# A change to a kernel

A Trainium2 kernel in Tile. Each change is traced through the code before it is run; then its result is given, and at the end why.

## The inputs

From the reference program:

~~~python
kernel_name = 'mk_gnn_resnorm_d4_gnn_r32_0a8a3d'
~~~

The reference program's inputs, by name, type and shape:

~~~text
x: float32 [3125, 256]
src: int32 [50000]
dst: int32 [50000]
edge_attr_10: float32 [50000, 10]
edge_attr_4: float32 [50000, 4]
L0_gnn_w_in: float32 [256, 256]
L0_gnn_b_in: float32 [256]
L0_gnn_ln1_g: float32 [2, 256]
L0_gnn_ln1_b: float32 [2, 256]
L0_gnn_ln2_g: float32 [2, 256]
L0_gnn_ln2_b: float32 [2, 256]
L0_gnn_wq: float32 [2, 256, 256]
L0_gnn_bq: float32 [2, 256]
L0_gnn_wk: float32 [2, 256, 256]
L0_gnn_bk: float32 [2, 256]
L0_gnn_wv: float32 [2, 256, 256]
L0_gnn_bv: float32 [2, 256]
L0_gnn_wo: float32 [2, 256, 256]
L0_gnn_bo: float32 [2, 256]
L0_gnn_w1: float32 [2, 256, 1024]
L0_gnn_b1: float32 [2, 1024]
L0_gnn_w2: float32 [2, 1024, 256]
L0_gnn_b2: float32 [2, 256]
L1_gnn_W: float32 [256, 64]
L1_gnn_Wl: float32 [4, 64]
L1_gnn_Wr: float32 [4, 64]
L1_gnn_b: float32 [64]
L2_gnn_W1: float32 [256, 256]
L2_gnn_b1: float32 [256]
L2_gnn_W2: float32 [256, 256]
L2_gnn_b2: float32 [256]
L2_gnn_a: float32 [1]
L3_gnn_w_00_0: float32 [64, 64]
L3_gnn_w_11_0: float32 [64, 64]
L3_gnn_w_01_1: float32 [64, 64]
L3_gnn_w_10_1: float32 [64, 64]
L3_gnn_fc_w1: float32 [10, 64]
L3_gnn_fc_w2: float32 [64, 1]
~~~

## The kernel

This version passes the check below. Parts that the changes do not touch are left out, as marked.

~~~python
import math
from contextlib import ExitStack
import concourse.bass as bass
import concourse.tile as tile
from concourse import mybir
# ... lines 6 to 11 stand in the diff
AX = mybir.AxisListType
PSUM = bass.MemoryType.PSUM
DRAM = bass.MemoryType.DRAM
P = 128
D = 256
N = 3125
NN = 25
NP = NN * P
E = 50000
NT = 391
EP = NT * P
G = 5
NC = 16
TC = 25
CE = TC * P
H = 8
DH = D // H
FF = 1024
LAYERS = 2
H1, D1 = 4, 64
ZROW = EP
BIG = 1.0e30
SILU_NORM = 1.679177
GROUPS = [(j, min(G, NT - j)) for j in range(0, NT, G)]
NODE_GROUPS = [(t, min(4, NN - t)) for t in range(0, NN, 4)]
# ... lines 37 to 61 stand in the diff
        self.nc.sync.dma_start(t, src)
        return t
    def weight(self, pool, w, name):
        t = pool.tile([P, w.shape[0] // P, w.shape[1]], F32, name=name)
        self.nc.sync.dma_start(t, w.rearrange("(k p) f -> p k f", p=P))
        return t
    def gather(self, out, table, idx):
        self.nc.gpsimd.indirect_dma_start(
            out=out, out_offset=None, in_=table,
            in_offset=bass.IndirectOffsetOnAxis(ap=idx, axis=0))
    def transposed(self, psum, sbuf, src, name):
        nc = self.nc
        tp = psum.tile([P, D // P, P], F32, name=name + "_p")
        for k in range(D // P):
            nc.tensor.transpose(tp[:, k, :], src[:, k * P:(k + 1) * P], self.ident)
        ts = sbuf.tile([P, D // P, P], F32, name=name)
        nc.scalar.copy(ts, tp)
        return ts
    def stats(self, sbuf, src, mv):
        nc = self.nc
        st = sbuf.tile([P, nc.vector.BN_STATS_DIM], F32, name="bn_st")
        nc.vector.bn_stats(st, src)
        nc.vector.bn_aggr(mv, st)
    def rstd(self, pool, mv, name):
        nc = self.nc
        r = pool.tile([P, NN], F32, name=name)
        nc.scalar.activation(r, mv[:, :, 1], AF.Sqrt, bias=self.eps)
        nc.vector.reciprocal(r, r)
        return r
    def normed(self, out, src, mv, r, t):
        self.nc.vector.tensor_scalar(out, src, mv[:, t, 0:1], r[:, t:t + 1],
                                     op0=ALU.subtract, op1=ALU.mult)
    def radial(self, wts):
        nc, tc, a = self.nc, self.tc, self.a
        B, F = 8, 64
        with tc.tile_pool(name="rad1", bufs=1) as cp, tc.tile_pool(name="rad", bufs=3) as sp, \
                tc.tile_pool(name="radp", bufs=2, space=PSUM) as pp:
            w1 = cp.tile([10, F], F32, name="fc1")
            nc.sync.dma_start(w1, a["L3_gnn_fc_w1"])
            w2 = self.bcast(cp, a["L3_gnn_fc_w2"], F, "fc2")
# ... lines 102 to 104 left out
            for j0 in range(0, NT, B):
# ... lines 106 to 108 left out
                hp = pp.tile([P, B, F], F32, name="rad_p")
# ... lines 110 to 117 left out
    def table_row(self, row, pos):
        nc, n = self.nc, pos.shape[-1]
        with self.tc.tile_pool(name="tr", bufs=1) as cp:
# ... lines 121 to 127 left out
    def sort(self, key_i, key_f, row_pool, tag):
# ... lines 129 to 131 left out
        with tc.tile_pool(name="so1", bufs=1) as cp:
            tri = cp.tile([P, P], F32, name="tri")
            nc.vector.tensor_scalar(tri, self.iota, self.part, None, op0=ALU.is_lt)
            lower = cp.tile([P, P], F32, name="lower")
# ... lines 136 to 138 left out
            ones = cp.tile([NHI, NLO], F32, name="ones")
# ... lines 140 to 142 left out
            with tc.tile_pool(name="dig", bufs=1) as dp:
# ... lines 144 to 155 left out
            first = cp.tile([NHI, NLO], F32, name="first")
            last = cp.tile([NHI, NLO], F32, name="last")
            with tc.tile_pool(name="soh", bufs=1, space=PSUM) as pq:
# ... lines 159 to 163 left out
                tot = cp.tile([NHI, 1], F32, name="tot")
# ... lines 165 to 167 left out
                base = cp.tile([NHI, 1], F32, name="base")
# ... lines 169 to 179 left out
            before = cp.tile([P, NT], F32, name="before")
# ... lines 181 to 185 left out
                run = sp.tile([NHI, B, NLO], F32, name="run")
# ... lines 187 to 195 left out
                    oht = sp.tile([NHI, B, P], F32, name="oht")
                    nc.scalar.copy(oht[:, :n, :], oht_p[:, :n, :])
                    nxt = sp.tile([NHI, B, NLO], F32, name="run") if j0 + B < NT else None
# ... lines 199 to 223 left out
    def permuted(self, row, pay, width, tag):
        nc, tc = self.nc, self.tc
        table = self.dram.tile([EP, width], F32, name="table_" + tag)
        group = "scatter_" + tag
        for j in range(NT):
            i = nc.gpsimd.indirect_dma_start(
                out=table, out_offset=bass.IndirectOffsetOnAxis(ap=row[:, j:j + 1], axis=0),
                in_=pay[:, j, :], in_offset=None)
            tc.declare_no_dep(i.ins, group=group, reason="a permutation writes each row once")
            tc.add_to_no_dep_group(group, i.ins)
        return table
# ... lines 235 to 237 left out
        o.rows = k.tile([P, NT, width], F32, name="rows_" + tag)
        nc.sync.dma_start(o.rows, table.rearrange("(p j) w -> p j w", p=P))
        o.key = o.rows[:, :, 0]
# ... lines 241 to 245 left out
        o.has = k.tile([P, NN], F32, name="has_" + tag)
        o.inv = k.tile([P, NN], F32, name="inv_" + tag)
        o.cont = k.tile([P, NN, LCH], F32, name="cont_" + tag)
        with self.tc.tile_pool(name="ord", bufs=1) as cp:
            deg = cp.tile([P, NN], F32, name="deg")
# ... lines 251 to 255 left out
            at = cp.tile([P, NN], F32, name="at")
# ... lines 257 to 276 left out
            base = cp.tile([P, NN], F32, name="base")
# ... lines 278 to 281 left out
    def sums_table(self, tag, width, fill=None):
        nc = self.nc
        table = self.dram.tile([EP + 1, width], F32, name="sums_" + tag)
        with self.tc.tile_pool(name="zr", bufs=1) as cp:
# ... lines 286 to 291 left out
    def edge_sums(self, o, table, width, load, mult, extra=None):
        nc, tc = self.nc, self.tc
        to = table[:EP, :].rearrange("(p j) f -> p j f", p=P)
        with tc.tile_pool(name="es", bufs=2) as sp, \
# ... lines 296 to 309 left out
                    acc = po.tile([P, 512], F32, name="acc")
# ... lines 311 to 315 left out
    def carries(self, pool, table, width):
        nc = self.nc
        last = pool.tile([P, LCH, width], F32, name="last")
        r0, full = (P - 1) * NT, (LCH - 1) * P
        nc.sync.dma_start(last[:, :LCH - 1, :],
                          table[r0:r0 + full, :width].rearrange("(c p) f -> p c f", p=P))
        nc.sync.dma_start(last[:LREST, LCH - 1, :], table[r0 + full:r0 + full + LREST, :width])
        return last
    def node_sums(self, o, table, last, t, out, width, sbuf, psum):
        nc = self.nc
        self.gather(out, table, o.end[:, t:t + 1])
        pick = sbuf.tile([P, LCH, P], F32, name="pick")
        nc.vector.tensor_tensor(pick, self.iota[:, None, :].to_broadcast([P, LCH, P]),
                                o.cont[:, t, :, None].to_broadcast([P, LCH, P]), op=ALU.is_equal)
        acc = psum.tile([P, width], F32, name="carry")
        for c in range(LCH):
            m = P if c < LCH - 1 else LREST
            nc.tensor.matmul(acc, pick[:m, c, :], last[:m, c, :], start=(c == 0), stop=(c == LCH - 1))
        nc.vector.tensor_add(out[:, :width], out[:, :width], acc)
    def chunk_keys(self, o):
        nc, tc = self.nc, self.tc
        rows = self.dram.tile([NC * TC, P], F32, name="key_rows")
        with tc.tile_pool(name="ck", bufs=1) as cp, tc.tile_pool(name="ckp", bufs=1, space=PSUM) as pp:
            kt = cp.tile([P, LCH, P], F32, name="kt")
            nc.vector.memset(kt[:, LCH - 1, :], float(NP - 1))
            kp = pp.tile([P, LCH, P], F32, name="kp")
# ... lines 342 to 351 left out
        with tc.tile_pool(name="mx", bufs=1) as cp, \
                tc.tile_pool(name="mxp", bufs=2, space=PSUM) as pp, \
                tc.tile_pool(name="mxq", bufs=1, space=PSUM) as pq:
            key = cp.tile([P, CE], F32, name="key")
# ... lines 356 to 359 left out
            pen = cp.tile([P, CE], F32, name="pen")
# ... lines 361 to 366 left out
                tp = pp.tile([P, 4, P], F32, name="tp")
# ... lines 368 to 398 left out
            row = cp.tile([1, 4, H, NC], F32, name="row")
# ... lines 400 to 416 left out
            far = cp.tile([P, 2], F32, name="far")
# ... lines 418 to 423 left out
                tp = pp.tile([P, 4, P], F32, name="tp")
# ... lines 425 to 432 left out
        with tc.tile_pool(name="qkv1", bufs=1) as cp, tc.tile_pool(name="qkv", bufs=2) as sp, \
                tc.tile_pool(name="qkvp", bufs=2, space=PSUM) as pp:
            wt = cp.tile([P, D // P, 3 * D], F32, name="wqkv")
            bt = cp.tile([P, 3 * D], F32, name="bqkv")
# ... lines 437 to 441 left out
            mv = cp.tile([P, NN, 2], F32, name="mv")
# ... lines 443 to 448 left out
                xn = sp.tile([P, D], F32, name="xn")
# ... lines 450 to 459 left out
                qkv = sp.tile([P, 3 * D], F32, name="qkv")
# ... lines 461 to 464 left out
                qk = sp.tile([P, D], F32, name="qk")
# ... lines 466 to 472 left out
        scale = 1.0 / math.sqrt(DH)
        W = D + H
        sums = self.sums_table(f"att{l}", W + H, (W, -BIG))
# ... lines 476 to 481 left out
            with tc.tile_pool(name="sc", bufs=3) as sp:
# ... lines 483 to 524 left out
            b1 = cp.tile([P, FF // P], F32, name="b1f")
# ... lines 526 to 534 left out
                res = gp.tile([P, NN, W + H], F32, name="res")
# ... lines 536 to 538 left out
                top = gp.tile([P, NN, H], F32, name="top")
# ... lines 540 to 543 left out
                cs = gp.tile([P, NN, H], F32, name="cs")
                nc.vector.tensor_sub(cs, s_self, top)
                nc.scalar.activation(cs, cs, AF.Exp, scale=scale)
                rz = gp.tile([P, NN, H], F32, name="rz")
# ... lines 548 to 554 left out
                    vt = sp.tile([P, D], F32, name="vt")
# ... lines 556 to 570 left out
            with tc.tile_pool(name="ffn", bufs=2) as sp, \
                    tc.tile_pool(name="ffnp", bufs=2, space=PSUM) as pp:
                for t0, n in NODE_GROUPS:
                    xt = sp.tile([P, D // P, 4, P], F32, name="xt2")
# ... lines 575 to 584 left out
                    hid = sp.tile([P, FF // P, 4 * P], F32, name="hid")
# ... lines 586 to 602 left out
        with tc.tile_pool(name="in1", bufs=1) as cp, tc.tile_pool(name="in", bufs=2) as sp, \
                tc.tile_pool(name="inp", bufs=2, space=PSUM) as pp:
# ... lines 605 to 612 left out
    def layer0(self, h, s_self, tables, o):
        nc, tc = self.nc, self.tc
        key_rows = self.chunk_keys(o)
        for l in range(LAYERS):
            if l:
                tables, _ = self.qkv(l, h, s_self)
            self.attention_block(l, h, s_self, tables, o, key_rows)
        with tc.tile_pool(name="l0e", bufs=2) as sp, tc.tile_pool(name="l0e1", bufs=1) as cp:
            mv = cp.tile([P, NN, 2], F32, name="mv_x")
            for t in range(NN):
                nc.vector.tensor_add(self.x[:, t, :], self.x[:, t, :], h[:, t, :])
                self.stats(sp, self.x[:, t, :], mv[:, t, :])
            self.norm_x(cp, mv)
    def norm_x(self, cp, mv, store=None):
        r = self.rstd(cp, mv, "r_x")
        for t in range(NN):
            self.normed(self.x[:, t, :], self.x[:, t, :], mv, r, t)
            if store is not None:
                n = min(P, N - t * P)
                self.nc.sync.dma_start(store[t * P:t * P + n, :], self.x[:n, t, :])
    def layer1(self, o):
        nc, tc, a = self.nc, self.tc, self.a
        W = D + H1
        dst_tab = self.dram.tile([NP, D1 + H1], F32, name="l1_dst")
        src_tab = self.dram.tile([NP, H1], F32, name="l1_src")
        sums = self.sums_table("l1", W)
        with tc.tile_pool(name="l1w", bufs=1) as cp, tc.tile_pool(name="l1s", bufs=2) as sp, \
# ... lines 640 to 651 left out
                y_p = pp.tile([P, D1 + 2 * H1], F32, name="y_p")
# ... lines 653 to 659 left out
        with tc.tile_pool(name="l1e", bufs=3) as sp:
# ... lines 661 to 681 left out
        with tc.tile_pool(name="l1n1", bufs=1) as cp, tc.tile_pool(name="l1n", bufs=2) as sp, \
# ... lines 683 to 688 left out
            mv = cp.tile([P, NN, 2], F32, name="mv_x")
# ... lines 690 to 708 left out
    def row_sums(self, o, table, tag):
        nc, tc = self.nc, self.tc
        sums = self.sums_table(tag, D)
        with tc.tile_pool(name="rs", bufs=3) as sp:
            def load(j0, n):
                g = sp.tile([P, G, D], F32, name="rg")
                for i in range(n):
                    self.gather(g[:, i, :], table, o.other_i[:, j0 + i:j0 + i + 1])
                return g
            def mult(i, j, same, acc, g):
                nc.tensor.matmul(acc[:, :D], same, g[:, i, :], start=True, stop=True)
                return D
            self.edge_sums(o, sums, D, load, mult)
        return sums
    def prelu(self, out, y, slope, sp):
        nc = self.nc
        neg = sp.tile([P, D], F32, name="neg2")
        nc.vector.tensor_scalar(neg, y, 0.0, slope, op0=ALU.min, op1=ALU.mult)
        nc.vector.scalar_tensor_tensor(out, y, 0.0, neg, op0=ALU.max, op1=ALU.add)
    def layer2(self, by_src, by_dst):
        nc, tc, a = self.nc, self.tc, self.a
        with tc.tile_pool(name="l2", bufs=1) as lp:
            slope = self.bcast(lp, a["L2_gnn_a"], 1, "slope")
            h = lp.tile([P, NN, D], F32, name="h2")
            mv = lp.tile([P, NN, 2], F32, name="mv_x")
            for n in (1, 2):
# ... lines 735 to 737 left out
                with tc.tile_pool(name="l2w", bufs=1) as cp, tc.tile_pool(name="l2s", bufs=2) as sp, \
                        tc.tile_pool(name="l2p", bufs=2, space=PSUM) as pp:
# ... lines 740 to 742 left out
                        y_p = pp.tile([P, D], F32, name="y2_p")
                        for k in range(D // P):
                            nc.tensor.matmul(y_p, xt[:, k, :], w[:, k, :], start=(k == 0), stop=(k == 1))
                        y = sp.tile([P, D], F32, name="y2")
# ... lines 747 to 749 left out
                with tc.tile_pool(name="l2w", bufs=1) as cp, tc.tile_pool(name="l2s", bufs=2) as sp, \
                        tc.tile_pool(name="l2p", bufs=2, space=PSUM) as pp:
                    last = self.carries(cp, sums, D)
                    for t in range(NN):
                        res = sp.tile([P, D], F32, name="res2")
# ... lines 755 to 758 left out
                with tc.tile_pool(name="l2w", bufs=1) as cp, tc.tile_pool(name="l2s", bufs=2) as sp, \
                        tc.tile_pool(name="l2p", bufs=2, space=PSUM) as pp:
# ... lines 761 to 775 left out
    def layer3(self, o, out):
# ... lines 777 to 781 left out
        with tc.tile_pool(name="l3w", bufs=1) as cp, tc.tile_pool(name="l3s", bufs=2) as sp, \
                tc.tile_pool(name="l3p", bufs=2, space=PSUM) as pp:
# ... lines 784 to 792 left out
            for t in range(NN):
# ... lines 794 to 799 left out
                y_p = pp.tile([P, 2, 4, M], F32, name="y3_p")
# ... lines 801 to 805 left out
        with tc.tile_pool(name="l3e", bufs=3) as sp:
# ... lines 807 to 811 left out
            def mult(i, j, same, acc, g):
                ws = sp.tile([P, 4, P], F32, name="ws")
# ... lines 814 to 824 left out
        with tc.tile_pool(name="l3n1", bufs=1) as cp, tc.tile_pool(name="l3n", bufs=2) as sp, \
                tc.tile_pool(name="l3np", bufs=2, space=PSUM) as pp:
            last = self.carries(cp, sums, D)
            mv = cp.tile([P, NN, 2], F32, name="mv_x")
            for t in range(NN):
                res = sp.tile([P, D], F32, name="res3")
                self.node_sums(o, sums, last, t, res, D, sp, pp)
                x = self.x[:, t, :]
                nc.vector.tensor_add(x[:, :M], x[:, :M], res[:, :M])
                nc.vector.tensor_add(x[:, M:].rearrange("p (o m) -> p o m", m=3),
                                     x[:, M:].rearrange("p (o m) -> p o m", m=3),
                                     res[:, M:].rearrange("p (m o) -> p o m", m=3))
                self.stats(sp, x, mv[:, t, :])
            self.norm_x(cp, mv, out)
    def run(self, out):
        nc, tc, a = self.nc, self.tc, self.a
        nc.sync.dma_start(self.x, a["x"].rearrange("(t p) d -> p t d", p=P))
        with tc.tile_pool(name="h", bufs=1) as hp:
            h = hp.tile([P, NN, D], F32, name="h")
            s_self = hp.tile([P, NN, H], F32, name="s_self")
            with tc.tile_pool(name="ed", bufs=1) as ep:
                ki, kf = {}, {}
                for n in ("src", "dst"):
                    ki[n] = ep.tile([P, NT], I32, name="ki_" + n)
                    nc.sync.dma_start(ki[n], a[n])
                    kf[n] = ep.tile([P, NT], F32, name="kf_" + n)
                    nc.vector.tensor_copy(kf[n], ki[n])
                pay_s = ep.tile([P, NT, 2], F32, name="pay_s")
                nc.vector.tensor_copy(pay_s[:, :, 0], kf["src"])
                nc.vector.tensor_copy(pay_s[:, :, 1], kf["dst"])
                pay_d = ep.tile([P, NT, 6], F32, name="pay_d")
                nc.vector.tensor_copy(pay_d[:, :, 0], kf["dst"])
                nc.vector.tensor_copy(pay_d[:, :, 1], kf["src"])
                row_s, span_s = self.sort(ki["src"], kf["src"], ep, "src")
                tab_s = self.permuted(row_s, pay_s, 2, "src")
                row_d, span_d = self.sort(ki["dst"], kf["dst"], ep, "dst")
                self.radial(pay_d[:, :, 2:6])
                tab_d = self.permuted(row_d, pay_d, 6, "dst")
                self.project(h)
                tables, scores = self.qkv(0, h, s_self)
            with tc.issue_after(scores.ins):
                by_dst = self.order(tab_d, 6, span_d, "dst")
                by_src = self.order(tab_s, 2, span_s, "src")
            self.layer0(h, s_self, tables, by_dst)
# ... lines 869 to 874 stand in the diff
    for name, v in inputs.items():
        v = np.asarray(v)
        if name in ("src", "dst"):
            v = np.concatenate([v, np.full(EP - E, NP - 1, v.dtype)]).reshape(NT, P).T
        elif name == "edge_attr_4":
            v = np.concatenate([v, np.zeros((EP - E, 4), v.dtype)]).reshape(NT, P, 4).transpose(1, 0, 2)
        elif name == "edge_attr_10":
            v = np.concatenate([v, np.zeros((EP - E, 10), v.dtype)]).T
        elif name == "x":
            v = np.concatenate([v, np.zeros((NP - N, D), v.dtype)])
        elif name in ("L1_gnn_Wl", "L1_gnn_Wr"):
            v = v.T
        arrays[name] = np.ascontiguousarray(v)
    return arrays
def kernel(**inputs):
    import concourse.bacc as bacc
    from concourse.bass_utils import run_bass_kernel_spmd
    nc = bacc.Bacc("TRN2", target_bir_lowering=False, num_devices=1)
    arrays, aps = {}, {}
    for name, v in _laid_out(inputs).items():
        arrays[f"in_{name}"] = v
        aps[name] = nc.dram_tensor(f"in_{name}", v.shape, mybir.dt.from_np(v.dtype), kind="ExternalInput").ap()
    out = nc.dram_tensor("out", (N, D), F32, kind="ExternalOutput").ap()
    with tile.TileContext(nc) as tc, ExitStack() as ctx:
        Gnn(ctx, tc, aps).run(out)
    return run_bass_kernel_spmd(nc, [arrays], core_ids=[0]).results[0]["out"]
~~~

## The check

Each version is built for the chip and then run in the instruction-level simulator with its race detector on. The run must end, and the outputs must be finite and agree with the reference within bounds. A version can fail by a data race, a semaphore race, a deadlock, NaN or inf, wrong values, a read of memory that it has not written, or a refusal by the build. The simulator fills memory that was never written with NaN and refuses most reads of bytes that still belong to an earlier tile. Tile gives a tile its slot at its first write; tiles of one tag take their slots in the order in which the code first writes them, while other ready work may be reordered; a deadlock over slots is found when the kernel is built.

## Change 1, to the kernel above

~~~diff
--- before.py
+++ after.py
@@ -6,6 +6,7 @@
 from concourse.masks import make_identity
 F32 = mybir.dt.float32
 I32 = mybir.dt.int32
+I16 = mybir.dt.int16
 BF16 = mybir.dt.bfloat16
 AF = mybir.ActivationFunctionType
 ALU = mybir.AluOpType
@@ -37,25 +38,22 @@
 NHI, NLO = NP // 64, 64
 LCH = -(-NT // P)
 LREST = NT - (LCH - 1) * P
+S = 17
+CAP = S * P
+W = 48
+ER = 408
+EL = ER * P
+TAIL = 8191
+GP = 2
 class Order:
     pass
-class Gnn:
-    def __init__(self, ctx, tc, a):
+class General:
+    def __init__(self, ctx, tc, a, shared):
         self.tc, self.nc, self.a = tc, tc.nc, a
-        nc = self.nc
+        self.__dict__.update(shared.__dict__)
         self.keep = k = ctx.enter_context(tc.tile_pool(name="keep", bufs=1))
         self.dram = ctx.enter_context(tc.tile_pool(name="dram", bufs=1, space=DRAM))
         self.x = k.tile([P, NN, D], F32, name="x")
-        self.ident = k.tile([P, P], F32, name="ident")
-        make_identity(nc, self.ident)
-        self.iota = k.tile([P, P], F32, name="iota")
-        nc.gpsimd.iota(self.iota, pattern=[[1, P]], base=0, channel_multiplier=0,
-                       allow_small_or_imprecise_dtypes=True)
-        self.part = k.tile([P, 1], F32, name="part")
-        nc.gpsimd.iota(self.part, pattern=[[0, 1]], base=0, channel_multiplier=1,
-                       allow_small_or_imprecise_dtypes=True)
-        self.eps = k.tile([P, 1], F32, name="eps")
-        nc.vector.memset(self.eps, 1e-5)
     def bcast(self, pool, vec, width, name):
         t = pool.tile([P, width], F32, name=name)
         src = bass.AP(tensor=vec.tensor, offset=vec.offset, ap=[[0, P], [1, width]])
@@ -869,6 +867,522 @@
         self.layer1(by_src)
         self.layer2(by_src, by_dst)
         self.layer3(by_dst, out)
+class Shared:
+    pass
+class Sorted(General):
+    def metadata(self):
+        nc, k = self.nc, self.keep
+        self.at = [nc.sync.value_load(self.first[0:1, t:t + 1], min_val=0, max_val=E) for t in range(NN)]
+        self.src = k.tile([P, NN, S], I32, name="src_i")
+        self.key = k.tile([P, NN, S], F32, name="key_n")
+        with self.tc.tile_pool(name="md", bufs=1) as cp:
+            d = cp.tile([P, NN, S], I16, name="key16")
+            for t in range(NN):
+                nc.sync.dma_start(self.src[:, t, :], self.run_of(self.e_src, t))
+                nc.sync.dma_start(d[:, t, :], self.run_of(self.e_dst, t))
+            base = cp.tile([P, NN], F32, name="base")
+            nc.vector.tensor_scalar(base, self.iota[:, :NN], float(P), None, op0=ALU.mult)
+            nc.vector.tensor_tensor(self.key, d, base[:, :, None].to_broadcast([P, NN, S]), op=ALU.subtract)
+            self.node = k.tile([P, NN], F32, name="node")
+            nc.vector.tensor_scalar(self.node, base, self.part, None, op0=ALU.add)
+    def run_of(self, rows, t):
+        return rows[bass.ds(self.at[t], CAP)].rearrange("(p s) -> p s", s=S)
+    def one_hot(self, pool, t):
+        oh = pool.tile([P, S, P], F32, name="oh")
+        self.nc.vector.tensor_tensor(oh, self.iota[:, None, :].to_broadcast([P, S, P]),
+                                     self.key[:, t, :, None].to_broadcast([P, S, P]), op=ALU.is_equal)
+        return oh
+    def load_weights(self, l):
+        a, w = self.a, Shared()
+        cp = self.wp
+        w.wo = self.weight(cp, a["L0_gnn_wo"][l], "wo")
+        w.w1 = self.weight(cp, a["L0_gnn_w1"][l], "w1")
+        w.w2 = self.weight(cp, a["L0_gnn_w2"][l], "w2")
+        w.bo = self.bcast(cp, a["L0_gnn_bo"][l], D, "bo")
+        w.b2 = self.bcast(cp, a["L0_gnn_b2"][l], D, "b2f")
+        w.g2 = self.bcast(cp, a["L0_gnn_ln2_g"][l], D, "g2")
+        w.be2 = self.bcast(cp, a["L0_gnn_ln2_b"][l], D, "be2")
+        w.b1 = cp.tile([P, FF // P], F32, name="b1f")
+        with self.nc.allow_non_contiguous_dma(reason="a bias by partition"):
+            self.nc.sync.dma_start(w.b1, a["L0_gnn_b1"][l].rearrange("(f p) -> p f", p=P))
+        return w
+    def load_qkv(self, l):
+        nc, a, w, cp = self.nc, self.a, Shared(), self.wp
+        w.w = cp.tile([P, D // P, 3 * D], F32, name="wqkv")
+        w.b = cp.tile([P, 3 * D], F32, name="bqkv")
+        for i, n in enumerate("qkv"):
+            m, b = a["L0_gnn_w" + n][l], a["L0_gnn_b" + n][l]
+            nc.sync.dma_start(w.w[:, :, i * D:(i + 1) * D], m.rearrange("(k p) f -> p k f", p=P))
+            nc.sync.dma_start(w.b[:, i * D:(i + 1) * D],
+                              bass.AP(tensor=b.tensor, offset=b.offset, ap=[[0, P], [1, D]]))
+        w.g = self.bcast(cp, a["L0_gnn_ln1_g"][l], D, "g1")
+        w.be = self.bcast(cp, a["L0_gnn_ln1_b"][l], D, "b1")
+        w.q = self.dram.tile([NP, D], F32, name=f"q{l}")
+        w.kv = self.dram.tile([NP, 2 * D], F32, name=f"kv{l}")
+        return w
+    def layernorm(self, sp, out, src, gain=None, bias=None):
+        nc = self.nc
+        mv = sp.tile([P, 2], F32, name="mv")
+        self.stats(sp, src, mv)
+        r = sp.tile([P, 1], F32, name="rstd")
+        nc.scalar.activation(r, mv[:, 1:2], AF.Sqrt, bias=self.eps)
+        nc.vector.reciprocal(r, r)
+        nc.vector.tensor_scalar(out, src, mv[:, 0:1], r, op0=ALU.subtract, op1=ALU.mult)
+        if gain is not None:
+            nc.vector.tensor_mul(out, out, gain)
+            nc.vector.tensor_add(out, out, bias)
+    def qkv_tile(self, w, t, sp, pp):
+        nc = self.nc
+        xn = sp.tile([P, D], F32, name="xn")
+        self.layernorm(sp, xn, self.x[:, t, :], w.g, w.be)
+        xt = self.transposed(pp, sp, xn, "xt")
+        y = sp.tile([P, 3 * D], F32, name="qkv")
+        for c0, n in ((0, 2 * D), (2 * D, D)):
+            y_p = pp.tile([P, 2 * D], F32, name="mm")
+            for k in range(D // P):
+                nc.tensor.matmul(y_p[:, :n], xt[:, k, :], w.w[:, k, c0:c0 + n], start=(k == 0), stop=(k == 1))
+            nc.vector.tensor_add(y[:, c0:c0 + n], y_p[:, :n], w.b[:, c0:c0 + n])
+        nc.sync.dma_start(w.q[t * P:(t + 1) * P, :], y[:, :D])
+        nc.sync.dma_start(w.kv[t * P:(t + 1) * P, :], y[:, D:])
+        qk = sp.tile([P, D], F32, name="qk")
+        nc.vector.tensor_mul(qk, y[:, :D], y[:, D:2 * D])
+        nc.vector.tensor_reduce(self.s_self[:, t, :], qk.rearrange("p (h d) -> p h d", d=DH), AX.X, ALU.add)
+    def project_all(self, w):
+        nc, tc, a = self.nc, self.tc, self.a
+        with tc.tile_pool(name="in1", bufs=1) as cp, tc.tile_pool(name="in", bufs=2) as sp, \
+                tc.tile_pool(name="inp", bufs=2, space=PSUM) as pp:
+            wi = self.weight(cp, a["L0_gnn_w_in"], "w_in")
+            b = self.bcast(cp, a["L0_gnn_b_in"], D, "b_in")
+            for t in range(NN):
+                x0 = sp.tile([P, D], F32, name="x0")
+                nc.sync.dma_start(x0, a["x"][t * P:(t + 1) * P, :])
+                xt = self.transposed(pp, sp, x0, "xt")
+                p = pp.tile([P, 2 * D], F32, name="mm")
+                for k in range(D // P):
+                    nc.tensor.matmul(p[:, :D], xt[:, k, :], wi[:, k, :], start=(k == 0), stop=(k == 1))
+                nc.vector.tensor_add(self.x[:, t, :], p[:, :D], b)
+                self.qkv_tile(w, t, sp, pp)
+    def attend(self, l, qw, w, nxt):
+        nc, tc, a = self.nc, self.tc, self.a
+        scale = 1.0 / math.sqrt(DH)
+        L = D + H
+        KV = 2 * D + H
+        with ExitStack() as at:
+            pool = lambda n, b, **k: at.enter_context(tc.tile_pool(name=n, bufs=b, **k))
+            kp, op, ep, sp, hp = pool("kv", 2), pool("ohp", 1), pool("oht", 2), pool("sm", 2), pool("hidp", 1)
+            qp, ap = pool("qe", 2, space=PSUM), pool("acc", 1, space=PSUM)
+            tp, pp = pool("tp", 1, space=PSUM), pool("post", 1, space=PSUM)
+            mp = pool("mm", 2, space=PSUM)
+            done = []
+            for t in range(NN):
+                kv = kp.tile([P, S, KV], F32, name="kv")
+                for s in range(S):
+                    self.gather(kv[:, s, :2 * D], qw.kv, self.src[:, t, s:s + 1])
+                q = sp.tile([P, D], F32, name="q")
+                nc.sync.dma_start(q, qw.q[t * P:(t + 1) * P, :])
+                keys = ep.tile([P, CAP], I16, name="keys", bufs=1)
+                run = self.e_dst[bass.ds(self.at[t], CAP)]
+                nc.sync.dma_start(keys, bass.AP(tensor=run.tensor, offset=run.offset, ap=[[0, P], [1, CAP]]))
+                oht = ep.tile([P, CAP], F32, name="oht")
+                if l == 0:
+                    nc.vector.tensor_scalar(oht, keys, self.node[:, t:t + 1], 0.0, op0=ALU.is_equal,
+                                            op1=ALU.add, accum_out=self.deg[:, t:t + 1])
+                    before = tp.tile([P, 1], F32, name="before")
+                    nc.tensor.matmul(before, self.lower, self.deg[:, t:t + 1], start=True, stop=True)
+                    nc.vector.tensor_copy(self.row[:, t:t + 1], before)
+                else:
+                    nc.vector.tensor_scalar(oht, keys, self.node[:, t:t + 1], None, op0=ALU.is_equal)
+                slots = oht.rearrange("n (p s) -> n s p", s=S)
+                sc = sp.tile([P, S, H], F32, name="sc")
+                for s0 in range(0, S, 2):
+                    n = min(2, S - s0)
+                    qe = qp.tile([P, 2, D], F32, name="qe")
+                    for i in range(n):
+                        nc.tensor.matmul(qe[:, i, :], slots[:, s0 + i, :], q, start=True, stop=True)
+                    nc.vector.tensor_mul(kv[:, s0:s0 + n, :D], kv[:, s0:s0 + n, :D], qe[:, :n, :])
+                    nc.vector.tensor_reduce(sc[:, s0:s0 + n, :],
+                                            kv[:, s0:s0 + n, :D].rearrange("p s (h d) -> p s h d", d=DH),
+                                            AX.X, ALU.add)
+                edges = self.scores[t % 2]
+                nc.sync.dma_start(edges[:CAP, :].rearrange("(p s) h -> p s h", s=S), sc)
+                mine = sp.tile([P, W, H], F32, name="mine")
+                nc.gpsimd.indirect_dma_start(
+                    out=mine.rearrange("p w h -> p (w h)"), out_offset=None,
+                    in_=bass.AP(tensor=edges.tensor, offset=edges.offset, ap=[[H, CAP], [1, W * H]]),
+                    in_offset=bass.IndirectOffsetOnAxis(ap=self.row[:, t:t + 1], axis=0))
+                pen = sp.tile([P, W], F32, name="pen")
+                nc.vector.tensor_scalar(pen, self.iota[:, :W], self.deg[:, t:t + 1], -BIG,
+                                        op0=ALU.is_ge, op1=ALU.mult)
+                nc.vector.tensor_add(mine, mine, pen[:, :, None].to_broadcast([P, W, H]))
+                top = sp.tile([P, H], F32, name="top")
+                nc.vector.tensor_reduce(top, mine.rearrange("p w h -> p h w"), AX.X, ALU.max)
+                nc.vector.tensor_max(top, top, self.s_self[:, t, :])
+                te = tp.tile([P, S, H], F32, name="te")
+                for s in range(S):
+                    nc.tensor.matmul(te[:, s, :], slots[:, s, :], top, start=True, stop=True)
+                nc.vector.tensor_sub(sc, sc, te)
+                ex = kv[:, :, 2 * D:]
+                nc.scalar.activation(ex, sc, AF.Exp, scale=scale)
+                oh = self.one_hot(op, t)
+                for s0 in range(0, S, 4):
+                    n = min(4, S - s0)
+                    v = kv[:, s0:s0 + n, D:2 * D].rearrange("p s (h d) -> p s h d", d=DH)
+                    nc.vector.tensor_mul(v, v, ex[:, s0:s0 + n, :, None].to_broadcast([P, n, H, DH]))
+                acc = ap.tile([P, L], F32, name="acc")
+                for s in range(S):
+                    nc.tensor.matmul(acc, oh[:, s, :], kv[:, s, D:], start=(s == 0), stop=(s == S - 1))
+                cs = sp.tile([P, H], F32, name="cs")
+                nc.vector.tensor_sub(cs, self.s_self[:, t, :], top)
+                nc.scalar.activation(cs, cs, AF.Exp, scale=scale)
+                rz = sp.tile([P, H], F32, name="rz")
+                nc.vector.tensor_add(rz, cs, acc[:, D:])
+                nc.vector.reciprocal(rz, rz)
+                has = sp.tile([P, 1], F32, name="has")
+                nc.vector.tensor_scalar(has, self.deg[:, t:t + 1], 0.0, None, op0=ALU.is_gt)
+                nc.vector.tensor_scalar(rz, rz, has, None, op0=ALU.mult)
+                vt = sp.tile([P, D], F32, name="vt")
+                nc.sync.dma_start(vt, qw.kv[t * P:(t + 1) * P, D:])
+                vh, head = vt.rearrange("p (h d) -> p h d", d=DH), [P, H, DH]
+                nc.vector.tensor_mul(vh, vh, cs[:, :, None].to_broadcast(head))
+                nc.vector.tensor_add(vt, vt, acc[:, :D])
+                nc.vector.tensor_mul(vh, vh, rz[:, :, None].to_broadcast(head))
+                agt = self.transposed(pp, sp, vt, "xt")
+                y_p = mp.tile([P, 2 * D], F32, name="mm")
+                for k in range(D // P):
+                    nc.tensor.matmul(y_p[:, :D], agt[:, k, :], w.wo[:, k, :], start=(k == 0), stop=(k == 1))
+                h = self.x[:, t, :]
+                nc.vector.tensor_add(h, h, w.bo)
+                nc.vector.tensor_add(h, h, y_p[:, :D])
+                done.append(t)
+                if len(done) == GP or t == NN - 1:
+                    self.ffn(done, w, sp, hp, pp, mp)
+                    for u in done:
+                        if nxt is not None:
+                            self.qkv_tile(nxt, u, sp, _Two(pp, mp))
+                        else:
+                            x0 = sp.tile([P, D], F32, name="x0")
+                            nc.sync.dma_start(x0, a["x"][u * P:(u + 1) * P, :])
+                            nc.vector.tensor_add(x0, x0, self.x[:, u, :])
+                            self.layernorm(sp, self.x[:, u, :], x0)
+                    done = []
+    def ffn(self, tiles, w, sp, hp, pp, mp):
+        nc, n = self.nc, len(tiles)
+        xt = hp.tile([P, D // P, GP, P], F32, name="xt2")
+        for i, t in enumerate(tiles):
+            xn = sp.tile([P, D], F32, name="xn")
+            self.layernorm(sp, xn, self.x[:, t, :], w.g2, w.be2)
+            tp = pp.tile([P, D // P, P], F32, name="xt_p")
+            for k in range(D // P):
+                nc.tensor.transpose(tp[:, k, :], xn[:, k * P:(k + 1) * P], self.ident)
+            nc.scalar.copy(xt[:, :, i, :], tp)
+        hid = hp.tile([P, FF // P, GP * P], F32, name="hid")
+        for f in range(FF // P):
+            y_p = mp.tile([P, 2 * D], F32, name="mm")
+            for k in range(D // P):
+                nc.tensor.matmul(y_p[:, :n * P], w.w1[:, k, f * P:(f + 1) * P],
+                                 xt[:, k, :n, :].rearrange("p t e -> p (t e)"), start=(k == 0), stop=(k == 1))
+            nc.scalar.activation(hid[:, f, :n * P], y_p[:, :n * P], AF.Gelu, bias=w.b1[:, f:f + 1])
+        for i, t in enumerate(tiles):
+            y_p = mp.tile([P, 2 * D], F32, name="mm")
+            for f in range(FF // P):
+                nc.tensor.matmul(y_p[:, :D], hid[:, f, i * P:(i + 1) * P], w.w2[:, f, :],
+                                 start=(f == 0), stop=(f == FF // P - 1))
+            h = self.x[:, t, :]
+            nc.vector.tensor_add(h, h, w.b2)
+            nc.vector.tensor_add(h, h, y_p[:, :D])
+    def layer0(self, qw):
+        nc = self.nc
+        self.scores = []
+        with self.tc.tile_pool(name="sz", bufs=1) as cp:
+            z = cp.tile([P, H], F32, name="zs")
+            nc.vector.memset(z, 0.0)
+            for i in range(2):
+                t = self.dram.tile([CAP + P, H], F32, name=f"scores{i}")
+                nc.sync.dma_start(t[CAP:, :], z)
+                self.scores.append(t)
+        w = self.load_weights(0)
+        nxt = self.load_qkv(1)
+        self.attend(0, qw, w, nxt)
+        self.attend(1, nxt, self.load_weights(1), None)
+    def to_dst(self, table, mid):
+        nc, tc = self.nc, self.tc
+        with tc.tile_pool(name="td", bufs=3) as gp, tc.tile_pool(name="tdo", bufs=2) as sp, \
+                tc.tile_pool(name="tdp", bufs=2, space=PSUM) as pp:
+            for t in range(NN):
+                g = gp.tile([P, S, D], F32, name="rg")
+                for s in range(S):
+                    self.gather(g[:, s, :], table, self.src[:, t, s:s + 1])
+                oh = self.one_hot(sp, t)
+                acc = pp.tile([P, D], F32, name="acc2")
+                for s in range(S):
+                    nc.tensor.matmul(acc, oh[:, s, :], g[:, s, :], start=(s == 0), stop=(s == S - 1))
+                res = sp.tile([P, D], F32, name="res2")
+                nc.scalar.activation(res, acc, AF.Copy, scale=self.inv[:, t:t + 1])
+                nc.sync.dma_start(mid[t * P:(t + 1) * P, :], res)
+    def layer2(self, by_src):
+        nc, tc, a = self.nc, self.tc, self.a
+        with tc.tile_pool(name="l2", bufs=1) as lp:
+            slope = self.bcast(lp, a["L2_gnn_a"], 1, "slope")
+            h = lp.tile([P, NN, D], F32, name="h2")
+            mv = lp.tile([P, NN, 2], F32, name="mv_x")
+            for n in (1, 2):
+                src = self.x if n == 1 else h
+                xw = self.dram.tile([NP, D], F32, name=f"xw{n}")
+                mid = self.dram.tile([NP, D], F32, name=f"mid{n}")
+                with tc.tile_pool(name="l2w", bufs=1) as cp, tc.tile_pool(name="l2s", bufs=2) as sp, \
+                        tc.tile_pool(name="l2p", bufs=2, space=PSUM) as pp:
+                    w = self.weight(cp, a[f"L2_gnn_W{n}"], "l2_W")
+                    for t in range(NN):
+                        xt = self.transposed(pp, sp, src[:, t, :], "xt3")
+                        y_p = pp.tile([P, D], F32, name="y2_p")
+                        for k in range(D // P):
+                            nc.tensor.matmul(y_p, xt[:, k, :], w[:, k, :], start=(k == 0), stop=(k == 1))
+                        y = sp.tile([P, D], F32, name="y2")
+                        nc.vector.tensor_copy(y, y_p)
+                        nc.sync.dma_start(xw[t * P:(t + 1) * P, :], y)
+                self.to_dst(xw, mid)
+                sums = self.row_sums(by_src, mid, f"l2o{n}")
+                with tc.tile_pool(name="l2w", bufs=1) as cp, tc.tile_pool(name="l2s", bufs=2) as sp, \
+                        tc.tile_pool(name="l2p", bufs=2, space=PSUM) as pp:
+                    last = self.carries(cp, sums, D)
+                    b = self.bcast(cp, a[f"L2_gnn_b{n}"], D, "l2_b")
+                    for t in range(NN):
+                        res = sp.tile([P, D], F32, name="res2")
+                        self.node_sums(by_src, sums, last, t, res, D, sp, pp)
+                        nc.vector.scalar_tensor_tensor(res, res, by_src.inv[:, t:t + 1], b,
+                                                       op0=ALU.mult, op1=ALU.add)
+                        if n == 1:
+                            self.prelu(h[:, t, :], res, slope, sp)
+                        else:
+                            nc.vector.tensor_add(res, res, self.x[:, t, :])
+                            self.prelu(res, res, slope, sp)
+                            nc.vector.tensor_add(self.x[:, t, :], self.x[:, t, :], res)
+                            self.stats(sp, self.x[:, t, :], mv[:, t, :])
+            self.norm_x(lp, mv)
+    def edge_weights(self):
+        nc, tc = self.nc, self.tc
+        rows = self.dram.tile([EL, 4], F32, name="e_w4")
+        with tc.tile_pool(name="ew", bufs=1) as cp, tc.tile_pool(name="ews", bufs=2) as sp, \
+                tc.tile_pool(name="ewp", bufs=2, space=PSUM) as pp:
+            w = cp.tile([P, NT, 4], F32, name="wts")
+            self.radial(w)
+            for c in range(LCH):
+                n = min(P, NT - c * P)
+                tp = pp.tile([P, 4, P], F32, name="w4_p")
+                for i in range(4):
+                    nc.tensor.transpose(tp[:n, i, :], w[:, c * P:c * P + n, i], self.ident)
+                o = sp.tile([P, P, 4], F32, name="w4")
+                nc.scalar.copy(o[:n].rearrange("r p i -> r i p"), tp[:n])
+                nc.sync.dma_start(rows[c * P * P:(c * P + n) * P, :].rearrange("(r p) i -> r p i", p=P), o[:n])
+            z = cp.tile([ER - NT, P * 4], F32, name="zw")
+            nc.vector.memset(z, 0.0)
+            nc.sync.dma_start(rows[EP:, :].rearrange("(r p) i -> r (p i)", p=P), z)
+        return rows
+    def layer3(self, rows, out):
+        nc, tc, a = self.nc, self.tc, self.a
+        M = 64
+        alpha = 1.0 / math.sqrt(2.0 * M)
+        tab = self.dram.tile([NP, D], F32, name="l3_tab")
+        with ExitStack() as at:
+            pool = lambda n, b, **k: at.enter_context(tc.tile_pool(name=n, bufs=b, **k))
+            cp, gp, sp, wp = pool("l3c", 1), pool("l3g", 3), pool("l3s", 2), pool("l3ws", 1)
+            ap, pp = pool("l3a", 2, space=PSUM), pool("l3p", 1, space=PSUM)
+            for t in range(NN):
+                y = sp.tile([P, D], F32, name="y3")
+                nc.vector.tensor_copy(y[:, :M], self.x[:, t, :M])
+                nc.scalar.copy(y[:, M:].rearrange("p (m o) -> p o m", m=3),
+                               self.x[:, t, M:].rearrange("p (o m) -> p o m", m=3))
+                nc.sync.dma_start(tab[t * P:(t + 1) * P, :], y)
+            w4 = cp.tile([P, NN, S, 4], F32, name="w4_n")
+            for t in range(NN):
+                nc.sync.dma_start(w4[:, t], rows[bass.ds(self.at[t], CAP), :].rearrange("(p s) k -> p s k", s=S))
+            blk = cp.tile([P, 5, D], F32, name="blk")
+            nc.vector.memset(blk, 0.0)
+            put = lambda i, half, col, n: nc.sync.dma_start(
+                blk[half * M:(half + 1) * M, i, col * M:(col + 1) * M], a["L3_gnn_" + n])
+            put(0, 0, 0, "w_00_0")
+            put(0, 1, 1, "w_10_1")
+            put(1, 0, 2, "w_10_1")
+            put(1, 1, 3, "w_10_1")
+            for m in range(3):
+                put(2 + m, 0, 1 + m, "w_01_1")
+                put(2 + m, 1, 0, "w_11_0")
+            nc.vector.tensor_scalar(blk, blk, alpha, None, op0=ALU.mult)
+            nc.vector.tensor_scalar(blk[M:, 2:, :], blk[M:, 2:, :], 1.0 / math.sqrt(3.0), None, op0=ALU.mult)
+            for t in range(NN):
+                g = gp.tile([P, S, D], F32, name="g3")
+                for s in range(S):
+                    self.gather(g[:, s, :], tab, self.src[:, t, s:s + 1])
+                oh = self.one_hot(wp, t)
+                acc0 = ap.tile([P, D], F32, name="acc0")
+                acc1 = ap.tile([P, 3, 2, M], F32, name="acc1")
+                for s in range(S):
+                    ws = sp.tile([P, 4, P], F32, name="ws")
+                    nc.vector.tensor_tensor(ws, oh[:, s, None, :].to_broadcast([P, 4, P]),
+                                            w4[:, t, s, :, None].to_broadcast([P, 4, P]), op=ALU.mult)
+                    nc.tensor.matmul(acc0, ws[:, 0, :], g[:, s, :], start=(s == 0), stop=(s == S - 1))
+                    gb = g[:, s, :].rearrange("p (b c) -> p b c", c=M)
+                    for m in range(3):
+                        nc.tensor.matmul(acc1[:, m], ws[:, 1 + m, :], gb[:, 0:m + 2:m + 1, :],
+                                         start=(s == 0), stop=(s == S - 1), skip_group_check=True)
+                sums = sp.tile([P, 5, P], F32, name="sums3")
+                nc.scalar.copy(sums[:, :2, :].rearrange("p a b -> p (a b)"), acc0)
+                nc.scalar.copy(sums[:, 2:, :], acc1.rearrange("p m b c -> p m (b c)"))
+                tp = pp.tile([P, 5, P], F32, name="tp3")
+                for i in range(5):
+                    nc.tensor.transpose(tp[:, i, :], sums[:, i, :], self.ident)
+                st = sp.tile([P, 5, P], F32, name="st3")
+                nc.scalar.copy(st, tp)
+                o = pp.tile([P, D], F32, name="o3")
+                for i in range(5):
+                    nc.tensor.matmul(o, st[:, i, :], blk[:, i, :], start=(i == 0), stop=(i == 4))
+                x = self.x[:, t, :]
+                nc.vector.tensor_add(x[:, :M], x[:, :M], o[:, :M])
+                nc.vector.tensor_add(x[:, M:].rearrange("p (o m) -> p o m", m=3),
+                                     x[:, M:].rearrange("p (o m) -> p o m", m=3),
+                                     o[:, M:].rearrange("p (m o) -> p o m", m=3))
+                y = sp.tile([P, D], F32, name="y3")
+                self.layernorm(sp, y, x)
+                n = min(P, N - t * P)
+                nc.sync.dma_start(out[t * P:t * P + n, :], y[:n, :])
+    def run(self, out):
+        nc, tc = self.nc, self.tc
+        k = self.keep
+        self.deg = k.tile([P, NN], F32, name="deg")
+        self.row = k.tile([P, NN], I32, name="row")
+        self.inv = k.tile([P, NN], F32, name="inv")
+        self.s_self = k.tile([P, NN, H], F32, name="s_self")
+        self.lower = k.tile([P, P], F32, name="lower")
+        nc.vector.tensor_scalar(self.lower, self.iota, self.part, None, op0=ALU.is_gt)
+        self.metadata()
+        with tc.tile_pool(name="ed", bufs=1) as ep:
+            ki = ep.tile([P, NT], I32, name="ki_src")
+            nc.sync.dma_start(ki, self.a["src"])
+            kd = ep.tile([P, NT], I32, name="ki_dst")
+            nc.sync.dma_start(kd, self.a["dst"])
+            kf = ep.tile([P, NT], F32, name="kf_src")
+            nc.vector.tensor_copy(kf, ki)
+            pay = ep.tile([P, NT, 2], F32, name="pay_s")
+            nc.vector.tensor_copy(pay[:, :, 0], kf)
+            nc.vector.tensor_copy(pay[:, :, 1], kd)
+            row_s, span_s = self.sort(ki, kf, ep, "src")
+            tab_s = self.permuted(row_s, pay, 2, "src")
+            rows = self.edge_weights()
+        with tc.tile_pool(name="w0", bufs=1) as self.wp:
+            qw = self.load_qkv(0)
+            self.project_all(qw)
+            self.layer0(qw)
+        by_src = self.order(tab_s, 2, span_s, "src")
+        nc.vector.tensor_scalar(self.inv, self.deg, 1.0, None, op0=ALU.max)
+        nc.vector.reciprocal(self.inv, self.inv)
+        self.layer1(by_src)
+        self.layer2(by_src)
+        self.layer3(rows, out)
+class _Two:
+    def __init__(self, small, mm):
+        self.small, self.mm = small, mm
+    def tile(self, shape, dtype, name):
+        return (self.mm if name == "mm" else self.small).tile(shape, dtype, name=name)
+class Gnn:
+    def __init__(self, ctx, tc, a):
+        self.tc, self.nc, self.a = tc, tc.nc, a
+        nc = self.nc
+        self.sh = sh = Shared()
+        k = ctx.enter_context(tc.tile_pool(name="consts", bufs=1))
+        self.dram = ctx.enter_context(tc.tile_pool(name="edram", bufs=1, space=DRAM))
+        self.k = k
+        sh.ident = k.tile([P, P], F32, name="ident")
+        make_identity(nc, sh.ident)
+        sh.iota = k.tile([P, P], F32, name="iota")
+        nc.gpsimd.iota(sh.iota, pattern=[[1, P]], base=0, channel_multiplier=0,
+                       allow_small_or_imprecise_dtypes=True)
+        sh.part = k.tile([P, 1], F32, name="part")
+        nc.gpsimd.iota(sh.part, pattern=[[0, 1]], base=0, channel_multiplier=1,
+                       allow_small_or_imprecise_dtypes=True)
+        sh.eps = k.tile([P, 1], F32, name="eps")
+        nc.vector.memset(sh.eps, 1e-5)
+    def edge_rows(self):
+        nc, tc, sh = self.nc, self.tc, self.sh
+        sh.e_src = self.dram.tile([EL], I32, name="e_src")
+        sh.e_dst = self.dram.tile([EL], I16, name="e_dst")
+        with tc.tile_pool(name="er", bufs=1) as cp, tc.tile_pool(name="erp", bufs=1, space=PSUM) as pp:
+            for n, to, dt, fill in (("src", sh.e_src, I32, 0), ("dst", sh.e_dst, I16, TAIL)):
+                ki = cp.tile([P, NT], I32, name="ei_" + n)
+                nc.sync.dma_start(ki, self.a[n])
+                kf = cp.tile([P, NT], F32, name="ef_" + n)
+                nc.vector.tensor_copy(kf, ki)
+                tp = pp.tile([P, LCH, P], F32, name="et_" + n)
+                o = cp.tile([P, LCH, P], dt, name="eo_" + n)
+                nc.vector.memset(o, fill)
+                for c in range(LCH):
+                    m = min(P, NT - c * P)
+                    nc.tensor.transpose(tp[:m, c, :], kf[:, c * P:c * P + m], sh.ident)
+                    nc.vector.tensor_copy(o[:m, c, :], tp[:m, c, :])
+                full = E // P
+                for c in range(LCH):
+                    m = min(P, full - c * P)
+                    nc.sync.dma_start(to[c * P * P:(c * P + m) * P].rearrange("(r e) -> r e", e=P), o[:m, c, :])
+                rest = E - full * P
+                c, r = divmod(full, P)
+                nc.sync.dma_start(to[full * P:E].rearrange("(r e) -> r e", r=1), o[r:r + 1, c, :rest])
+                z = cp.tile([1, EL - E], dt, name="ez_" + n)
+                nc.vector.memset(z, fill)
+                nc.sync.dma_start(to[E:].rearrange("(r e) -> r e", r=1), z)
+    def test(self):
+        nc, tc, sh = self.nc, self.tc, self.sh
+        sh.first = self.k.tile([1, NN], I32, name="first_t")
+        ok = self.k.tile([1, 1], I32, name="ok")
+        with tc.tile_pool(name="te", bufs=1) as cp, tc.tile_pool(name="tep", bufs=1, space=PSUM) as pp:
+            def shifted(by):
+                d = cp.tile([P, NT], I16, name=f"d{by}")
+                nc.sync.dma_start(d, sh.e_dst[by:by + EP].rearrange("(p j) -> p j", p=P))
+                f = cp.tile([P, NT], F32, name=f"f{by}")
+                nc.vector.tensor_copy(f, d)
+                return d, f
+            di, d = shifted(0)
+            _, nxt = shifted(1)
+            _, far = shifted(W)
+            ci, _ = shifted(CAP)
+            num = cp.tile([P, NN + 3], F32, name="num")
+            junk = cp.tile([P, NT], F32, name="junk")
+            for t in range(NN):
+                nc.vector.tensor_scalar(junk, d, float(t * P), 0.0, op0=ALU.is_lt, op1=ALU.add,
+                                        accum_out=num[:, t:t + 1])
+            nc.vector.scalar_tensor_tensor(junk, nxt, 0.0, d, op0=ALU.add, op1=ALU.is_lt,
+                                           accum_out=num[:, NN:NN + 1])
+            real = cp.tile([P, NT], F32, name="real")
+            nc.vector.tensor_scalar(real, d, float(NP), None, op0=ALU.is_lt)
+            nc.vector.tensor_tensor(junk, far, d, op=ALU.is_equal)
+            nc.vector.scalar_tensor_tensor(junk, junk, 0.0, real, op0=ALU.add, op1=ALU.mult,
+                                           accum_out=num[:, NN + 1:NN + 2])
+            tiles = []
+            for n, v in (("td", di), ("tc", ci)):
+                i = cp.tile([P, NT], I32, name=n)
+                nc.vector.tensor_copy(i, v)
+                nc.vector.tensor_scalar(i, i, 7, None, op0=ALU.logical_shift_right)
+                tiles.append(i)
+            nc.vector.tensor_tensor(junk, tiles[0], tiles[1], op=ALU.is_equal)
+            nc.vector.scalar_tensor_tensor(junk, junk, 0.0, real, op0=ALU.add, op1=ALU.mult,
+                                           accum_out=num[:, NN + 2:NN + 3])
+            ones = cp.tile([P, 1], F32, name="ones1")
+            nc.vector.memset(ones, 1.0)
+            tot = pp.tile([1, NN + 3], F32, name="tot")
+            nc.tensor.matmul(tot, ones, num, start=True, stop=True)
+            nc.vector.tensor_copy(sh.first, tot[:, :NN])
+            bad = cp.tile([1, 1], F32, name="bad")
+            nc.vector.tensor_reduce(bad, tot[:, NN:], AX.X, ALU.add)
+            nc.vector.tensor_scalar(ok, bad, 0.0, None, op0=ALU.is_equal)
+        return nc.values_load(ok[0:1, 0:1], min_val=0, max_val=1)
+    def run(self, out):
+        tc = self.tc
+        self.edge_rows()
+        ok = self.test()
+        with tc.If(ok > 0) as cmp:
+            with ExitStack() as s:
+                Sorted(s, tc, self.a, self.sh).run(out)
+        with cmp.Else():
+            with ExitStack() as s:
+                General(s, tc, self.a, self.sh).run(out)
 def _laid_out(inputs):
     import numpy as np
     arrays = {}
~~~

### Trace

1. The diff in order.
   - Constants: I16, S=17, CAP=2176, W=48, ER=408, EL=52224, TAIL=8191, GP=2.
   - `Gnn` becomes `General`, and ident, iota, part and eps move to a pool "consts" shared through `shared.__dict__`.
   - New `Sorted`: `metadata` (25 registers `at[t]`, tiles src_i, key_n, key16, node), weights in pool `wp`, `project_all`, `attend` (PSUM tags qe, acc, before, te, xt_p, mm), `ffn`, `to_dst`, `layer2`, `edge_weights`, `layer3` (PSUM tags acc0, acc1, tp3, o3), `run`.
   - New `Gnn`: `edge_rows`, `test`, and a `tc.If` that picks `Sorted` or `General`.

2. `edge_rows`: does every byte of e_src and e_dst have a writer? `full` = 50000//128 = 390. For c = 0..3, m = 128, 128, 128, 6. `divmod(390, 128)` = (3, 6), so `o[6:7, 3, :80]` fills 49920..49999, and `z` fills 50000..52223. Row 6 of chunk 3 exists because `m` in the transpose loop is 7 there. All 52224 elements are covered. The two `et_` tags take one 2 KiB bank each.

3. `test`: are the shifts in bounds? The largest is 2176 + 50048 = 52224 = EL. `num` has 28 columns: 25 counts of dst below 128t, one order fault, one degree fault (more than 48) and one tile fault (more than 2176 edges). The tail 8191 shifted right by 7 is 63, which matches no real tile. `ok` is 1 when dst is sorted, no node has more than 48 edges and no tile is overfull. 50000 edges over 3125 nodes is 16 per node, or 2048 per full tile, below CAP. The input generator is not printed. This path is built for sorted inputs; unsorted ones would take `General`.

4. Register windows: `max_val=E`, so at + CAP ≤ 52176 < 52224. In `run_of`, edge at[t]+17p+s lands at `[p, t, s]`. Edges beyond the tile have a key outside 0..127, so `one_hot` gives zero. Tail sources are 0, a real row. Every kv row that `attend` gathers is written by `project_all` or `qkv_tile`.

5. `attend`, l=0, t=0. `oht[n, e]` is 1 where key e is node n, and `accum_out` gives the degree. `lower[k, m]` is 1 for m > k, so `before` is the exclusive prefix sum. `slots[:, s, :]` has columns 17p+s, which matches the gathers. Can `mine` read unwritten score rows? The last possible start, 2175, reads 48 rows to 2222, and rows 2176..2303 were zeroed from `z`. Whether `indirect_dma_start` takes its row multiplier from the step H or from the shape of the overlapping AP is not shown by the printed lines; this stays a small open risk.

6. PSUM in `attend`: qe 2, acc 1, before 1, te 1, xt_p 1, mm 2 = 8 banks, exactly the available count. The matmuls into qe and te are single-shot, start and stop both True. A later start clears bits but not data, so earlier slices survive. `acc` is one region with start only at s=0.

7. SBUF in `attend`, in bytes.
   - kv 70720, oh 8704, keys 4352, oht 17408, hp 10240.
   - The `sp` tiles are about 10688 each set, 21376 with two buffers. The subtotal is 132800.
   - `wp`: 6144+3072+2048+2048+8192+8192+4096+32 = 33824.
   - keep is about 30880 and consts about 1248. The sum is about 198750 against about 208 KiB.
   - The later `order` tiles in keep add about 7000 (rows 3136, other_i, cont and small ones). That leaves about 7000, partly resting on unprinted tiles. No overflow is shown.

8. Slots: `load_qkv(1)` reuses tag wqkv with one buffer. The old tile's last reader is in `project_all`, written earlier, so the release comes. `load_weights(1)` follows `attend(0)` likewise. The groups are (0,1) through (22,23), then (24) alone with n=1, and `xt[:, k, :1, :]` is written. Scores alternate on `t % 2`, with the ordering tracked by tile. No slot cycle appears.

9. `edge_weights`: chunks of 128, 128, 128 and 7 rows write up to EP, and `z` of 17 partitions fills rows 50048..52223. PSUM takes 2 + 2 banks with `radial`. `to_dst` accumulates one region per bank, start at s=0, so it closes.

10. `layer3` PSUM: acc0 2, acc1 2, tp3 2560 bytes = 2 banks, o3 1, giving 7. Transpose slices 0..3 of tp3 lie in the first bank and slice 4 in the second, so no slice crosses a bank.

11. `acc1` is `[P, 3, 2, M]`, 1536 bytes in one bank, and holds three regions of 512 bytes. The loop is `for s` outside, `for m in range(3)` inside, with `start=(s == 0)` for each m. Do the three groups disturb each other? The Trainium skill's page on PSUM says that a first matmul clears the written bits over the whole 2 KiB bank on the quadrants written, and that a following matmul without the flag overwrites where the bit is clear.
    - s=0, m=0: bank cleared, columns 0..127 written and set.
    - s=0, m=1: bank cleared again, so bits 0..127 are off; columns 128..255 set.
    - s=0, m=2: cleared again; only 256..383 set.
    - s=1, m=0: start False, bits off, so the s=0 sum is overwritten. The same happens for m=1. m=2 adds.
    - s=2..16: all bits set, all add. At s=16 regions 0 and 1 hold slots 1..16 only.
    
    `skip_group_check=True` changes no bits; by its name it only silences a check. The page says that such a loss raises no error.

12. Does the loss reach the output? Slot s=0 holds edges at[t]+17p, about one edge in 17. Their contribution is missing from the x and y components of acc1, which `sums[:, 2:, :]` carries through `blk` into scalar outputs (`w_11_0`) and vector outputs (`w_01_1`). A node of degree 16 usually has one such edge. Nothing later restores it; `layernorm` only rescales. All values stay finite. The operand `gb[:, 0:m+2:m+1, :]` picks blocks (0,1), (0,2), (0,3), as intended.

13. Weighing: coverage, windows, banks and slots close. The open points are the indirect row step and register pressure from 25 live SP values. The certain fault on the sorted path is the repeated start in the shared acc1 bank, which drops one slot of seventeen for two of three components on every schedule. The forecast is finite wrong values, unless the inputs go to `General` or the bounds absorb the loss.

Verdict before the run: it gives wrong values (chance of passing: 25 in 100).

### Result

The version was refused by the build.

~~~text
AssertionError: indirect_dma_start: the indexed AP [[8, 2176], [1, 384]] (in_ when in_offset is given, out when out_offset is given) must be contiguous. The chip reads each indexed row at base + index * (product of the sizes after the offset axis) and ignores the AP's strides. Index a contiguous view instead, for example flatten the tensor and multiply the indices by the real row stride.
  line 1382, in run: Sorted(s, tc, self.a, self.sh).run(out)
  line 1274, in run: self.layer0(qw)
  line 1105, in layer0: self.attend(0, qw, w, nxt)
  line 1009, in attend: nc.gpsimd.indirect_dma_start(
~~~

## Trying a fix

Step 5 left this point open, and the message settles it. The call that fills `mine` in `attend` passes `in_` as `[[H, CAP], [1, W * H]]`, printed as `[[8, 2176], [1, 384]]`. Those rows overlap: they start 8 elements apart but are 384 long. The chip multiplies an index by the product of the sizes after axis 0, which is 384, while `self.row` counts score rows of `H` = 8 elements. Change 1 added both the view and the index. A repair has to supply a contiguous source whose index unit is one element, and offsets of 8 times the prefix count. Scaling where `self.row` is written covers both layers, since only this gather reads it. The other printed gathers go through `gather` with whole contiguous tables.

~~~diff
--- before.py
+++ after.py
@@ -990,5 +990,5 @@
                     before = tp.tile([P, 1], F32, name="before")
                     nc.tensor.matmul(before, self.lower, self.deg[:, t:t + 1], start=True, stop=True)
-                    nc.vector.tensor_copy(self.row[:, t:t + 1], before)
+                    nc.vector.tensor_scalar(self.row[:, t:t + 1], before, float(H), None, op0=ALU.mult)
                 else:
                     nc.vector.tensor_scalar(oht, keys, self.node[:, t:t + 1], None, op0=ALU.is_equal)
@@ -1009,5 +1009,5 @@
                 nc.gpsimd.indirect_dma_start(
                     out=mine.rearrange("p w h -> p (w h)"), out_offset=None,
-                    in_=bass.AP(tensor=edges.tensor, offset=edges.offset, ap=[[H, CAP], [1, W * H]]),
+                    in_=edges.rearrange("r (h o) -> (r h) o", o=1),
                     in_offset=bass.IndirectOffsetOnAxis(ap=self.row[:, t:t + 1], axis=0))
                 pen = sp.tile([P, W], F32, name="pen")
~~~

The view is contiguous with a product of 1. The largest offset is 2176 * 8 = 17408, exact in fp32, and 384 elements from it end at 17792, inside 18432. The length per index must come from `out`, as the message's advice implies. The refusal should go, but the repeated start in `acc1` from step 11 was hidden behind it and may give wrong values; register and space totals are also untested. A failure is more likely than a pass. Chance of passing: 27 in 100.

The patched version gave wrong values.

~~~text
output 0 (3125, 256): relative error 7.111e-02 (under 2e-2 is asked for); farthest at (2517, 26): -0.04073140397667885 for 1.5241732597351074
~~~

### A second try, on top of the first

The run shows that the refusal is gone and a fault it hid now shows. The error, 7.111e-02 against 2e-2, is finite, and the farthest element lies in column 26, a scalar channel. Steps 11 and 12 found what fits: in `layer3` the three groups of `acc1[:, m]` share one bank, and each passes `start=(s == 0)`. The start of m=1, then of m=2, clears the written bits of the earlier regions, so at s=1 regions 0 and 1 overwrite their slot 0 sums. Through `w_11_0` the loss reaches columns 0 to 63. A repair has to clear the bank once, before all three groups. The first start does that; separate double-buffered banks would need 11. `qe` and `te` add nothing across matmuls, so their repeated starts are harmless.

~~~diff
--- before.py
+++ after.py
@@ -1225,5 +1225,5 @@
                     for m in range(3):
                         nc.tensor.matmul(acc1[:, m], ws[:, 1 + m, :], gb[:, 0:m + 2:m + 1, :],
-                                         start=(s == 0), stop=(s == S - 1), skip_group_check=True)
+                                         start=(s == 0 and m == 0), stop=(s == S - 1), skip_group_check=True)
                 sums = sp.tile([P, 5, P], F32, name="sums3")
                 nc.scalar.copy(sums[:, :2, :].rearrange("p a b -> p (a b)"), acc0)
~~~

At s=0, m=0 clears the bank; m=1 and m=2 find clear bits in their columns and overwrite, and later slots add. This rests on queue order: m=0 must issue first. All three need the same `ws` and `g`, and the code writes m=0 first. No space or count changes. The remaining risk is a second numerical fault behind the same message; the new score gather only sets `top`, which cancels in the softmax. Chance of passing: 86 in 100.

The patched version passed the check.

The run confirms that the view, the scaled index and the single start pass together; it was not run on a chip. Each fault is cured, with no order added and nothing of the change given up. The first run shows that the build takes the flat view. The values in `mine` are weakly tested, since `top` cancels in the softmax, and view and scaling were not tried apart. The printed code shows no other place to mend. Both tries say "has to" where other repairs exist. By the message's rule, `edges` passed whole has rows of 8 elements, so the unscaled `self.row` would give the same addresses. For `acc1`, three banks with one buffer each would make 2 + 3 + 2 + 1 = 8 banks and fit. The three banks were not run.

## Why change 1 failed

The rule that decides the refusal comes from the message: a row's address is base + index * (product of the sizes after the offset axis), and the strides are ignored. A contiguous view of the refused shape would therefore fetch element 384r for index r, where the score rows need 8r. Before the change, the printed indirect DMAs indexed whole contiguous tables, whose row step equals that product.

The second fault has its rule on the Trainium skill's page on PSUM: a first matmul clears the written bits of the whole bank on the quadrants it writes, and a matmul without the flag overwrites where the bit is clear and adds where it is set. Groups on disjoint columns of one bank and the same quadrants may therefore share one start, on the first matmul issued there. The runs bear this out: between the wrong values and the pass, only that start condition was changed. Before the change, the printed `mult` of `row_sums` used single-shot matmuls, with `start=True, stop=True`, which have no later sum to lose.

On a chip. The build refuses this version, so no program exists and nothing reaches a chip.

The trace in hindsight. Step 5 reached the place, asked whether the row multiplier comes "from the step H or from the shape of the overlapping AP", and left it as "a small open risk"; step 13 then ranked it below the matmul finding. The printed operands already showed a row step of 8 against a row length of 384, unlike the whole tables indexed by the `gather` calls. A refusal there comes before any value is computed. Step 5 also gave the last start as 2175; it can be 2176, with trailing nodes without edges in a full tile, reading up to row 2223, still inside the zeroed rows.

Steps 11 and 12 named the second fault rightly, and their forecast of finite wrong values is what the first patched version gave once the build accepted it.

To carry over. When a change gives an indirect DMA a hand-built indexed AP, check that it is contiguous, and so that its row step equals the product of the sizes after the offset axis. If it is not, as with overlapping windows, the builder refuses the call. A refusal can also hide a second fault: where several accumulation groups on disjoint columns are open at once in the same bank and quadrants, one repair is to give the start flag only to the first matmul issued there; separate banks are another.
